# A change to a kernel

A Trainium2 kernel in raw Bass. Each change is traced through the code before it is run; then its result is given, and at the end why.

## The inputs

From the reference program:

~~~python
kernel_name = 'mk_cond_resid_d4_seqx_r4_0da226'
~~~

The reference program's inputs, by name, type and shape:

~~~text
x: float32 [2, 1024, 256]
cond_64: float32 [2, 64]
fside_16xSxS_0: float32 [16, 1024, 1024]
mask_BxS_bf1: bool [2, 1024]
mask_BxS_bk0: bool [2, 1024]
L0_cond_g_norm: float32 [256]
L0_cond_Wq: float32 [256, 1024]
L0_cond_Wkv: float32 [256, 128]
L0_cond_q_scale: float32 [64]
L0_cond_k_scale: float32 [64]
L0_cond_null_attn_bias: float32 [16]
L0_cond_w0: float32 [1, 256]
L0_cond_b0: float32 [256]
L0_cond_g0: float32 [256]
L0_cond_w1: float32 [256, 256]
L0_cond_b1: float32 [256]
L0_cond_g1: float32 [256]
L0_cond_w2: float32 [256, 16]
L0_cond_b2: float32 [16]
L0_cond_Wout: float32 [1024, 256]
L0_cond_g_out: float32 [256]
L1_cond_g_in: float32 [256]
L1_cond_null_attn_bias: float32 [16]
L1_cond_Wq: float32 [256, 1024]
L1_cond_Wkv: float32 [256, 128]
L1_cond_Wo: float32 [1024, 256]
L1_cond_g_out: float32 [256]
L2_cond_wt: float32 [8, 256]
L2_cond_wg: float32 [8, 64]
L2_cond_w_gate: float32 [8, 256, 128]
L2_cond_w_up: float32 [8, 256, 128]
L2_cond_w_down: float32 [8, 128, 256]
L2_cond_sw_gate: float32 [256, 256]
L2_cond_sw_up: float32 [256, 256]
L2_cond_sw_down: float32 [256, 256]
L3_cond_wt: float32 [8, 256]
L3_cond_wg: float32 [8, 64]
L3_cond_w_gate: float32 [8, 256, 128]
L3_cond_w_up: float32 [8, 256, 128]
L3_cond_w_down: float32 [8, 128, 256]
L3_cond_sw_gate: float32 [256, 256]
L3_cond_sw_up: float32 [256, 256]
L3_cond_sw_down: float32 [256, 256]
~~~

## The kernel

This version passes the check below. Parts that the changes do not touch are left out, as marked.

~~~python
import concourse.bass as bass
from concourse import mybir
from contextlib import ExitStack
F32 = mybir.dt.float32
F16 = mybir.dt.float16
I32 = mybir.dt.int32
U8 = mybir.dt.uint8
ALU = mybir.AluOpType
ACT = mybir.ActivationFunctionType
AX = mybir.AxisListType.X
P = 128
B, S, D = 2, 1024, 256
H, DH = 16, 64
INNER = H * DH
TILES = S // P
KC = D // P
HU = 4
HG = H // HU
UNITS = HG * B
STEPS = 2 * TILES
UW = HU * DH
E, M = 8, 128
SM = 256
G = 64
# ... lines 25 to 27 left out
WS = 256.0
# ... lines 29 to 32 left out
class Plan:
    def __init__(self):
        self.steps = STEPS * UNITS * HU
        self.groups = []
        self.first_group = []
# ... lines 38 to 42 left out
        self.first_group.append(len(self.groups))
    def tile(self, n):
        return (n // (UNITS * HU)) % TILES
    def layer(self, n):
        return n // (UNITS * HU * TILES)
    def unit(self, n):
# ... lines 49 to 54 stand in the diff
    plan = Plan()
    N = plan.steps
    ctx = ExitStack()
    with ctx:
        def sb(name, shape, dt=F32):
            return ctx.enter_context(nc.sbuf_tensor(name, shape, dt))
# ... lines 61 to 69 left out
        wkv = [sb(f"wkv{i}", [P, 2, KC, 2 * DH], F16) for i in range(2)]
        wo = [sb(f"wo{i}", [P, 2, INNER // P, D], F16) for i in range(2)]
        stage = sb("stage", [P, 2, 2048])
        k_a = [sb(f"k_a{i}", [P, B, S], F16) for i in range(2)]
        k_b = [sb(f"k_b{i}", [P, B, S], F16) for i in range(2)]
        v_s = [sb(f"v_s{i}", [P, B * TILES, 2, DH], F16) for i in range(2)]
# ... lines 76 to 81 left out
        xt = sb("xt", [P, 2, 2, B, KC, P], F16)
        xn = sb("xn", [P, B, D])
# ... lines 84 to 86 left out
        k_d = sb("k_d", [P, B, 2 * DH])
        k_sq = sb("k_sq", [P, B, DH])
        k_ss = sb("k_ss", [P, B])
# ... lines 90 to 97 stand in the diff
        d_null = sb("d_null", [P, HU])
        p_null = sb("p_null", [P, HU])
        denom = sb("denom", [P, HU])
        r_den = sb("r_den", [P, HU])
        o_null = sb("o_null", [P, HU, DH])
        o_raw = sb("o_raw", [P, HU, DH])
        o_n = sb("o_n", [P, HU, DH])
        ot_hi = sb("ot_hi", [P, UW], F16)
        ot_lo = sb("ot_lo", [P, UW], F16)
        y_acc = sb("y_acc", [P, B, D])
# ... lines 108 to 110 left out
        y_n = sb("y_n", [P, D])
        y_g = sb("y_g", [P, D])
        ident = sb("ident", [P, P])
        mhalf = sb("mhalf", [P, 16])
        k_scale = sb("k_scale", [P, DH])
# ... lines 116 to 122 stand in the diff
        kn_a = sb("kn_a", [P, 2], F16)
        kn_b = sb("kn_b", [P, 2], F16)
        g_in = [sb(f"g_in{i}", [P, KC]) for i in range(2)]
        g_out = [sb(f"g_out{i}", [P, D]) for i in range(2)]
        mask_words = probs[:, 0, :].bitcast(I32).rearrange("p (l n) -> p l n", l=2)
# ... lines 128 to 142 left out
        wt_n = sb("wt_n", [E, 2, D])
        wg_n = sb("wg_n", [E, 2, G])
        cond_n = sb("cond_n", [B, G])
        wt_s = sb("wt_s", [P, 2, 2, KC, E], F16)
# ... lines 147 to 153 stand in the diff
        gl = [sb(f"gl{i}", [P, CHUNK, E]) for i in range(6)]
        gm = [sb(f"gm{i}", [P, CHUNK]) for i in range(6)]
# ... lines 156 to 168 left out
        off_base, off_size, at = {}, {}, 0
# ... lines 170 to 173 left out
        tp = [pb(f"tp{i}", [P, 512]) for i in range(2)]
        op = pb("op", [P, 512])
        aux = pb("aux", [P, 512])
        def sems(part, names):
            return {name: sem(part + "_" + name) for name in names.split()}
        setup = sems("setup", """mhalf ident rel kn0 place ones penalty big pad nss nrinv nkd nt nka nkb
# ... lines 180 to 187 left out
        job_done = sem("job_done")
# ... lines 189 to 224 left out
        job_end = []
        for jn, (_, ends_, gain, per) in enumerate(jobs):
# ... lines 227 to 238 left out
        def load_job(eng, jn):
            if jn >= 2:
                eng.wait_ge(job_done, job_end[jn - 2])
# ... lines 242 to 244 left out
        def load_bias(eng, g):
            step, hg = g // HG, g % HG
            layer, t = step // TILES, step % TILES
            w = P * (t + 1)
            if g >= 2:
                eng.wait_ge(s["biased"], UNITS // HG * HU * (g - 1))
            if layer == 0:
                if step == 0:
                    eng.wait_ge(table_in[hg], 16)
                src = table[hg * HU:(hg + 1) * HU, :, (TILES - 1 - t) * P + P - 1:TILES * P + P - 1]\
                    .rearrange("h p j -> p h j")
            else:
                src = a["fside_16xSxS_0"][hg * HU:(hg + 1) * HU, t * P:(t + 1) * P, 0:w]\
                    .rearrange("h p j -> p h j")
            eng.dma_start(bias[:, g % 2, :, 0:w], src).then_inc(s_bias[g % 2], 16)
        HEAD_LOADS = 13
# ... lines 261 to 267 stand in the diff
            load_job(sp, 0)
            load_job(sp, 1)
# ... lines 270 to 275 left out
            for hg in range(HG):
                dst = bass.AP(table.tensor, hg * HU * P * (TAB + P), [[P * (TAB + P), HU], [TAB + P + 1, P], [1, TAB]])
                sp.dma_start(dst, tab[hg * HU:(hg + 1) * HU, :].unsqueeze(1).to_broadcast([HU, P, TAB]))\
                    .then_inc(table_in[hg], 16)
# ... lines 280 to 294 left out
        def _(pool):
# ... lines 296 to 320 left out
            def piece(n):
                jn, hi, lo, at_, w, gain, gc = pieces[n]
# ... lines 323 to 329 left out
                gp.tensor_tensor(lo, src, hi, ALU.subtract).then_inc(job_done, 1)
# ... lines 331 to 342 left out
            gp.tensor_scalar(null_r[:, :], null_r[:, :], 1e12, 1.0, ALU.min, ALU.mult).then_inc(setup["nrinv"], 1)
            rel_rstd(0)
            split_to(job_end[1])
            rel_rstd(1)
            split_to(job_end[2])
            for n in range(FIRST, LAST):
# ... lines 349 to 367 stand in the diff
                    if u >= 1:
                        pool.wait_ge(s["ot"], u)
# ... lines 370 to 380 stand in the diff
                    gp.tensor_scalar(q_r[:, :], q_r[:, :], 1e12 / WS, 1.0, ALU.min, ALU.mult).then_inc(s["q_r"], 1)
                g, at_g = divmod(n + 8, 2 * HU)
                if at_g == 0 and TILES * HG <= g < STEPS * HG:
# ... lines 384 to 388 left out
                if k == 3 and 0 <= m < NU:
                    u = m
# ... lines 391 to 396 stand in the diff
                    gp.tensor_tensor(denom[:, :], rows[:, u % 2, :], p_null[:, :], ALU.add).then_inc(s["denom"], 1)
                    if u >= 1:
                        pool.wait_ge(s["o_raw"], u)
                    gp.tensor_tensor(o_null[:, :, :], null_v[:, :].unsqueeze(1).to_broadcast([P, HU, DH]),
                                     p_null[:, :].unsqueeze(2).to_broadcast([P, HU, DH]), ALU.mult)\
                        .then_inc(s["o_null"], 1)
# ... lines 403 to 413 stand in the diff
                        gp.tensor_tensor(x_t, x_t, y_g[:, :], ALU.add).then_inc(s["x_new"], 1)
                if k == 1 and split[0] < job_end[9] and n >= 2 * HU * (2 * (pieces[split[0]][0] - 3) + 1):
                    split_to(split[0] + 1)
            split_to(job_end[9])
            pool.wait_ge(s["biased"], N)
# ... lines 419 to 425 left out
        def _(act):
            ac = nc.scalar
            for i, v in enumerate(("w0", "b0", "g0", "b1", "g1")):
                act.dma_start(rvec[:, i, :], bcast(a["L0_cond_" + v], D)).then_inc(s_in["rel"], 16)
            act.dma_start(k_scale[:, :], bcast(a["L0_cond_k_scale"], DH)).then_inc(s_in["head"], 16)
            act.dma_start(q_scale[:, :], bcast(a["L0_cond_q_scale"], DH)).then_inc(s_in["head"], 16)
            for i, pre in ((0, "L0_cond_"), (1, "L1_cond_")):
                act.dma_start(g_in[i][:, :], a[pre + ("g_norm" if i == 0 else "g_in")].rearrange("(k p) -> p k", p=P),
                              allow_slow_non_contiguous=True).then_inc(s_in["head"], 16)
                act.dma_start(g_out[i][:, :], bcast(a[pre + "g_out"], D)).then_inc(s_in["head"], 16)
# ... lines 436 to 450 left out
            for r in range(2):
                act.wait_ge(setup["z"], r + 1)
                ac.activation(re, rh, ACT.Exp, scale=-1.0).then_inc(setup["exp"], 1)
                for kc in range(KC):
                    act.wait_ge(setup["pt"], KC * r + kc + 1)
                    ac.activation(rht[:, kc, :, :].rearrange("p k n -> p (k n)"), sc[kc][:, :], ACT.Copy)\
                        .then_inc(setup["t"], 1)
            for n in range(FIRST, LAST):
                m, k = divmod(n, HU)
                i = n + 1
                if 0 <= i < N:
# ... lines 462 to 464 left out
                    if i >= 2:
                        act.wait_ge(s["pt"], plan.groups_done(i - 2))
                    if i % HU == 0 and u >= 2:
                        act.wait_ge(s["denom"], u - 1)
# ... lines 469 to 532 stand in the diff
                    if cn >= 2 and kc == 0:
                        act.wait_ge(f["gu"], EB * (cn - 1))
                    ac.activation(mx_hi[:, cn % 2, kc, :], bank[:, :], ACT.Copy).then_inc(f["xt_hi"], 1)
            def gate_exp(cn):
                act.wait_ge(f["shifted"], cn + 1)
                ac.activation(gl[1][:, :, :], gl[0][:, :, :], ACT.Exp).then_inc(f["exp"], 1)
            x_hi(0)
            gate_exp(0)
            for en in range(2 * CHUNKS * EB):
# ... lines 542 to 545 left out
                ac.activation(g_t, sc[en % 2][:, 0:512], ACT.Copy, scale=0.01 / WS).then_inc(f["tenth"], 1)
# ... lines 547 to 549 left out
                ac.activation(h_hi[:, en % 2, :], h_f[:, en % 2, :], ACT.Copy).then_inc(f["h_hi"], 1)
# ... lines 551 to 555 left out
        def _(dve):
# ... lines 557 to 627 left out
            for n in range(FIRST, LAST):
                m, k = divmod(n, HU)
                i = n + 2
                if 0 <= i < N:
# ... lines 632 to 635 left out
                    if i >= 2:
                        dve.wait_ge(s["probs"], i - 1)
# ... lines 638 to 645 left out
                    ve.tensor_tensor_reduce(out=biased[:, i % 2, 0:w], in0=sc[i % 2][:, 0:w],
                                            in1=bias[:, g % 2, i % HU, 0:w], scale=-1.0,
# ... lines 648 to 654 stand in the diff
                                     aux[:, 0:UW].rearrange("p (h d) -> p h d", h=HU),
                                     q_r[:, :].unsqueeze(2).to_broadcast([P, HU, DH]), ALU.mult).then_inc(s["q_nd"], 1)
                for T in range(STEPS):
# ... lines 658 to 664 stand in the diff
                            last = ve.bn_stats(st6[:, bt, :], x[:, tiles[bt], :])
                        link(last)
# ... lines 667 to 684 stand in the diff
                            dve.wait_ge(s["kv_r"], T + 1)
                            for bt in range(B):
                                last = ve.scalar_tensor_tensor(k_d[:, bt, 0:DH], kv_ps[:, bt, 0:DH],
                                                               k_r[:, bt:bt + 1], k_scale[:, :], ALU.mult, ALU.mult)
                            last.then_inc(s["kv_d"], 1)
# ... lines 690 to 707 stand in the diff
                    if u >= 2:
                        dve.wait_ge(s["d_null"], u - 1)
# ... lines 710 to 751 stand in the diff
                        .then_inc(s["q_ss"], 1)
# ... lines 753 to 763 stand in the diff
            def x_lo(cn):
                for kc, bank in enumerate((op, aux)):
                    dve.wait_ge(f["xt_hi"], KC * cn + kc + 1)
                    ve.tensor_tensor(mx_lo[:, cn % 2, kc, :], bank[:, :], mx_hi[:, cn % 2, kc, :], ALU.subtract)\
                        .then_inc(f["xt_lo"], 1)
            def over_e(t_):
                return t_[:, :].unsqueeze(2).to_broadcast([P, CHUNK, E])
            def gate_shift(cn):
# ... lines 772 to 778 left out
                ve.tensor_tensor(gl[0][:, :, :], gl[2][:, :, :], over_e(gm[0]), ALU.subtract).then_inc(f["shifted"], 1)
# ... lines 780 to 840 left out
        def _(pe):
            te = nc.tensor
            def three(out_, l_hi, l_lo, r_hi, r_lo, first, last):
                te.matmul(out_, l_hi, r_hi, start=first, stop=False)
                te.matmul(out_, l_hi, r_lo, start=False, stop=False)
                return te.matmul(out_, l_lo, r_hi, start=False, stop=last)
# ... lines 847 to 853 left out
            for l in range(2):
                for kc in range(KC):
                    at_ = (l * KC + kc) * E
# ... lines 857 to 860 left out
            for l in range(2):
                for b in range(B):
                    at_ = 64 + (l * B + b) * E
                    last = te.matmul(op[:, at_:at_ + E], cond_b[:, b, :], wg_t[:, l, :], start=True, stop=True)
            last.then_inc(setup["lg"], 1)
            for r in range(2):
                pe.wait_ge(setup["h"], r + 1)
                for kc in range(KC):
                    for k in range(TILES):
                        last = te.transpose(sc[kc][:, k * P:(k + 1) * P], rh[:, k, kc * P:(kc + 1) * P], ident[:, :])
                    last.then_inc(setup["pt"], 1)
# ... lines 872 to 888 left out
            def take_aux(*after):
                for sem_, value in free:
                    pe.wait_ge(sem_, value)
                free[:] = after
            def pv(gi):
                n, j0, nb = plan.groups[gi]
# ... lines 895 to 902 stand in the diff
                o_h = op[:, h * DH:(h + 1) * DH]
                for jj in range(nb):
                    j = j0 + jj
# ... lines 906 to 917 stand in the diff
                    if i == 0:
                        pe.wait_ge(setup["penalty"], 2)
                        pe.wait_ge(setup["mm"], 3)
                    if h == 0:
                        pe.wait_ge(s["q_dup"], u + 1)
                        pe.wait_ge(s["q_lo"], u + 1)
                        if u % UNITS == 0:
                            pe.wait_ge(s["k_lo"], u // UNITS + 1)
                    if i >= 2:
                        pe.wait_ge(s["biased"], i - 1)
                    cols = slice(h * P, (h + 1) * P)
                    w = P * (t + 1)
                    for c0 in range(0, w, 512):
                        cw = min(512, w - c0)
                        o_ = sc[i % 2][:, c0:c0 + cw]
                        te.matmul(o_, q_a[:, u % 2, cols], k_a[layer][:, bt, c0:c0 + cw], start=True, stop=False)
# ... lines 934 to 978 stand in the diff
                    pe.wait_ge(s["q_dup"], u + 1)
                    if u == 0:
                        pe.wait_ge(setup["big"], 1)
                    for h in range(HU):
                        cols = slice(h * P, (h + 1) * P)
                        te.matmul(aux[:, h:h + 1], q_a[:, u % 2, cols], kn_a[:, layer:layer + 1], start=True, stop=False)
# ... lines 985 to 1026 stand in the diff
                    take_aux((s["q_nd"], u + 1) if u < U0 else (s["q_na"], u - U0 + 1))
                    if hg == 0:
                        pe.wait_ge(s["xt_lo"], T + 1)
                        if T % TILES == 0:
                            pe.wait_ge(job_done, job_end[3 * layer])
                    for kc in range(KC):
                        cols = slice(hg * UW, (hg + 1) * UW)
                        last = three(aux[:, 0:UW], xt[:, T % 2, 0, bt, kc, :], xt[:, T % 2, 1, bt, kc, :],
# ... lines 1035 to 1040 stand in the diff
                    if cn == 0:
                        for sem_, value in free:
                            pe.wait_ge(sem_, value)
                        pe.wait_ge(s["x_new"], STEPS * B)
                    else:
                        pe.wait_ge(f["xt_lo"], KC * (cn - 1) + kc + 1)
# ... lines 1047 to 1053 left out
                    last.then_inc(f["xt"], 1)
            def logits(cn):
                layer = cn // CHUNKS
                pe.wait_ge(f["xt_lo"], KC * (cn + 1))
                for i_ in range(CHUNK):
                    cols = slice(i_ * P, (i_ + 1) * P)
# ... lines 1060 to 1081 left out
            def down(en):
# ... lines 1083 to 1090 left out
                for i_ in range(CHUNK):
                    if i_ % 2 == 0 and en >= 1:
                        pe.wait_ge(f["y"], CHUNK * (en - 1) + i_ + 2)
                    cols = slice(i_ * P, (i_ + 1) * P)
# ... lines 1095 to 1126 left out
~~~

## The check

Each version is built for the chip and then run in the instruction-level simulator with its race detector on. The run must end, and the outputs must be finite and agree with the reference within bounds. A version can fail by a data race, a semaphore race, a deadlock, NaN or inf, wrong values, a read of memory that it has not written, or a refusal by the build. The simulator fills memory that was never written with NaN and refuses most reads of bytes that still belong to an earlier tile.

## Change 1, to the kernel above

~~~diff
--- before.py
+++ after.py
@@ -49,6 +49,8 @@
         return n // HU
     def of(self, n):
         return range(self.first_group[n], self.first_group[n + 1])
+    def at(self, n):
+        return list(self.of(n)) if 0 <= n < self.steps else []
     def groups_done(self, n):
         return self.first_group[n + 1]
 def model(nc, a, out):
@@ -90,8 +92,8 @@
         k_r = sb("k_r", [P, B])
         biased = sb("biased", [P, 2, S])
         probs = sb("probs", [P, 2, S])
-        p_hi = sb("p_hi", [P, 3, 4 * P], F16)
-        p_lo = sb("p_lo", [P, 3, 4 * P], F16)
+        p_hi = sb("p_hi", [P, 4, 4 * P], F16)
+        p_lo = sb("p_lo", [P, 4, 4 * P], F16)
         neg_null = sb("neg_null", [P, 2, HU])
         neg_max = sb("neg_max", [P, 2, HU])
         rows = sb("rows", [P, 2, HU])
@@ -116,7 +118,7 @@
         q_scale = sb("q_scale", [P, DH])
         null_b = [sb(f"null_b{i}", [P, H]) for i in range(2)]
         null_k = sb("null_k", [P, DH])
-        null_kd = sb("null_kd", [P, 2, 2 * DH])
+        null_kd = p_hi[:, 0, :].bitcast(F32).rearrange("p (l n) -> p l n", l=2)
         null_v = sb("null_v", [P, DH])
         null_sq = sb("null_sq", [P, DH])
         null_r = sb("null_r", [P, 1])
@@ -147,7 +149,7 @@
         wt_f = sb("wt_f", [P, 2, KC, E])
         wg_t = sb("wg_t", [G, 2, E])
         cond_t = sb("cond_t", [G, B])
-        cond_b = sb("cond_b", [G, B, P])
+        cond_b = p_lo[0:G, 0, :].bitcast(F32).rearrange("p (b n) -> p b n", b=B)
         lg_half = sb("lg_half", [P, 2, B, E])
         place = sb("place", [P, E])
         mx_hi, mx_lo = (t_[:, :, :].rearrange("p a (k n) -> p a k n", k=KC) for t_ in (k_a[0], k_b[0]))
@@ -261,7 +263,7 @@
         NU = N // HU
         U0 = NU // 2
         STEP_N = UNITS * HU
-        FIRST, LAST = -16, N + 8
+        FIRST, LAST = -20, N + 8
         block = ctx.enter_context(nc.Block())
         @block.sync
         def _(sp):
@@ -349,19 +351,19 @@
                 m, k = divmod(n, HU)
                 for T in range(STEPS):
                     n0 = T * STEP_N
-                    if n == n0 - 15:
+                    if n == n0 - 18:
                         pool.wait_ge(s["x_st"], T + 1)
                         link(gp.tensor_scalar(rstd[:, :], mv[:, :, 1], EPS, 0.0, ALU.add, ALU.add))
                         gp.tensor_tensor(rstd[:, :], rstd[:, :], mhalf[:, 0:B], ALU.pow).then_inc(s["x_rs"], 1)
-                    if n == n0 - 9 and T < TILES:
+                    if n == n0 - 12 and T < TILES:
                         pool.wait_ge(s["kv_act"], 3 * (T + 1))
                         link(gp.tensor_tensor(k_r[:, :], k_ss[:, :], mhalf[:, 0:B], ALU.pow))
                         gp.tensor_scalar(k_r[:, :], k_r[:, :], 1e12 / WS, 1.0, ALU.min, ALU.mult)\
                             .then_inc(s["kv_r"], 1)
-                    if n == n0 - 7 and T < TILES:
+                    if n == n0 - 10 and T < TILES:
                         pool.wait_ge(s["kv_d"], T + 1)
                         gp.tensor_copy(k_d[:, :, DH:2 * DH], k_d[:, :, 0:DH]).then_inc(s["k_dup"], 1)
-                if k == 0 and 1 <= m <= NU:
+                if k == 1 and 1 <= m <= NU:
                     u = m - 1
                     pool.wait_ge(s["o_raw"], u + 1)
                     pool.wait_ge(s["r_den"], u + 1)
@@ -370,11 +372,11 @@
                     gp.tensor_tensor(o_n[:, :, :], o_raw[:, :, :],
                                      r_den[:, :].unsqueeze(2).to_broadcast([P, HU, DH]), ALU.mult)\
                         .then_inc(s["o_n"], 1)
-                if k == 0 and 0 <= m + 1 < NU:
-                    u = m + 1
+                if k == 3 and 0 <= m + 2 < NU:
+                    u = m + 2
                     pool.wait_ge(s["q_hi"], u + 1)
                     gp.tensor_copy(q_a[0:DH, u % 2, :], q_b[0:DH, u % 2, :]).then_inc(s["q_dup"], 1)
-                if k == 2 and 0 <= m + 2 < U0:
+                if k == 1 and 0 <= m + 2 < U0:
                     u = m + 2
                     pool.wait_ge(s["q_ss"], u + 1)
                     link(gp.tensor_tensor(q_r[:, :], q_ss[:, :], mhalf[:, 0:HU], ALU.pow))
@@ -391,6 +393,8 @@
                     pool.wait_ge(s["probs"], HU * (u + 1))
                     gp.tensor_tensor(d_null[:, :], neg_max[:, u % 2, :], neg_null[:, u % 2, :], ALU.subtract)\
                         .then_inc(s["d_null"], 1)
+                if k == 0 and 1 <= m <= NU:
+                    u = m - 1
                     pool.wait_ge(s["p_null"], u + 1)
                     if u >= 1:
                         pool.wait_ge(s["r_den"], u)
@@ -403,11 +407,11 @@
                 for p_ in range(STEPS * B):
                     T, bt = divmod(p_, B)
                     mu = T * UNITS + (HG - 1) * B + bt
-                    if n == HU * (mu + 1) + 3:
+                    if n == HU * (mu + 2):
                         pool.wait_ge(s["y_st"], p_ + 1)
                         link(gp.tensor_scalar(y_rs[:, :], y_mv[:, 1:2], EPS, 0.0, ALU.add, ALU.add))
                         gp.tensor_tensor(y_rs[:, :], y_rs[:, :], mhalf[:, 0:1], ALU.pow).then_inc(s["y_rs"], 1)
-                    if n == HU * (mu + 2) + 1:
+                    if n == HU * (mu + 2) + 2:
                         pool.wait_ge(s["y_n"], p_ + 1)
                         link(gp.tensor_tensor(y_g[:, :], y_n[:, :], g_out[T // TILES][:, :], ALU.mult))
                         x_t = x[:, bt * TILES + T % TILES, :]
@@ -469,64 +473,69 @@
                     ac.activation(probs[:, i % 2, 0:w], biased[:, i % 2, 0:w], ACT.Exp,
                                   bias=neg_max[:, u % 2, i % HU:i % HU + 1], scale=-1.0,
                                   accum_out=rows[:, u % 2, i % HU:i % HU + 1]).then_inc(s["probs"], 1)
-                for T in range(STEPS):
-                    n0 = T * STEP_N
-                    layer, t = divmod(T, TILES)
-                    if n == n0 - 13:
-                        act.wait_ge(s["xt"], T + 1)
-                        if T >= 2:
-                            act.wait_ge(s["q_proj"], UNITS * (T - 1))
-                        ac.activation(xt[:, T % 2, 0, :, :, :].rearrange("p b c n -> p (b c n)"), aux[:, :], ACT.Copy)\
-                            .then_inc(s["xt_hi"], 1)
-                    if n == n0 - 9:
-                        act.wait_ge(s["kv"], T + 1)
-                        kv_ps = aux[:, 0:B * 2 * DH].rearrange("p (b n) -> p b n", b=B)
-                        if layer == 0:
-                            for bt in range(B):
-                                ac.activation(k_sq[:, bt, :], kv_ps[:, bt, 0:DH], ACT.Square,
-                                              accum_out=k_ss[:, bt:bt + 1]).then_inc(s["kv_act"], 1)
-                        else:
-                            for i_ in range(2):
-                                ac.activation(k_d[:, :, i_ * DH:(i_ + 1) * DH], kv_ps[:, :, 0:DH], ACT.Copy,
-                                              scale=1.0 / WS).then_inc(s["kv_act"], 1)
-                        ac.activation(v_s[layer][:, t::TILES, 0, :], kv_ps[:, :, DH:2 * DH], ACT.Copy, scale=1.0 / WS)\
-                            .then_inc(s["kv_act"], 1)
-                    if n == n0 - 5:
-                        act.wait_ge(s["kt"], T + 1)
-                        ac.activation(k_a[layer][:, :, t * P:(t + 1) * P],
-                                      aux[:, 0:B * P].rearrange("p (b n) -> p b n", b=B), ACT.Copy)\
-                            .then_inc(s["k_hi"], 1)
-                if k == 0 and 0 <= m + 1 < NU:
-                    u = m + 1
+                if k == 3 and 0 <= m + 2 < NU:
+                    u = m + 2
                     act.wait_ge(s["q_t"], u + 1)
                     if u >= 2:
                         act.wait_ge(s["scores"], HU * (u - 1))
                     ac.activation(q_b[0:DH, u % 2, :], aux[0:DH, :], ACT.Copy).then_inc(s["q_hi"], 1)
-                if k == 3 and 0 <= m < NU:
-                    u = m
+                if k == 0 and 1 <= m <= NU:
+                    u = m - 1
                     act.wait_ge(s["d_null"], u + 1)
                     if u >= 1:
                         act.wait_ge(s["o_null"], u)
                     ac.activation(p_null[:, :], d_null[:, :], ACT.Exp).then_inc(s["p_null"], 1)
-                if 0 <= n < N:
-                    for gi in plan.of(n):
-                        nb = plan.groups[gi][2]
-                        act.wait_ge(s["pt"], gi + 1)
-                        if gi >= 3:
-                            act.wait_ge(s["pv"], gi - 2)
-                        ac.activation(p_hi[:, gi % 3, 0:nb * P], tp[gi % 2][:, 0:nb * P], ACT.Copy)\
-                            .then_inc(s["p_hi"], 1)
-                if k == 1 and 0 <= m - 1 < NU:
-                    u = m - 1
-                    act.wait_ge(s["ot"], u + 1)
-                    ac.activation(ot_hi[:, :], aux[:, 0:UW], ACT.Copy).then_inc(s["ot_hi"], 1)
-                if k == 2 and 0 <= m + 2 < NU:
+                if k == 1 and 0 <= m + 2 < NU:
                     u = m + 2
                     act.wait_ge(s["q_proj"], u + 1)
                     if u < U0:
                         ac.activation(q_sq[:, :], aux[:, 0:UW], ACT.Square).then_inc(s["q_sq"], 1)
                     else:
                         ac.activation(q_n[:, :], aux[:, 0:UW], ACT.Copy, scale=DH ** -0.5 / WS).then_inc(s["q_na"], 1)
+                def small():
+                    for T in range(STEPS):
+                        n0 = T * STEP_N
+                        layer, t = divmod(T, TILES)
+                        if n == n0 - 16:
+                            act.wait_ge(s["xt"], T + 1)
+                            if T >= 2:
+                                act.wait_ge(s["q_proj"], UNITS * (T - 1))
+                            ac.activation(xt[:, T % 2, 0, :, :, :].rearrange("p b c n -> p (b c n)"), aux[:, :], ACT.Copy)\
+                                .then_inc(s["xt_hi"], 1)
+                        if n == n0 - 12:
+                            act.wait_ge(s["kv"], T + 1)
+                            kv_ps = aux[:, 0:B * 2 * DH].rearrange("p (b n) -> p b n", b=B)
+                            if layer == 0:
+                                for bt in range(B):
+                                    ac.activation(k_sq[:, bt, :], kv_ps[:, bt, 0:DH], ACT.Square,
+                                                  accum_out=k_ss[:, bt:bt + 1]).then_inc(s["kv_act"], 1)
+                            else:
+                                for i_ in range(2):
+                                    ac.activation(k_d[:, :, i_ * DH:(i_ + 1) * DH], kv_ps[:, :, 0:DH], ACT.Copy,
+                                                  scale=1.0 / WS).then_inc(s["kv_act"], 1)
+                            ac.activation(v_s[layer][:, t::TILES, 0, :], kv_ps[:, :, DH:2 * DH], ACT.Copy, scale=1.0 / WS)\
+                                .then_inc(s["kv_act"], 1)
+                        if n == n0 - 8:
+                            act.wait_ge(s["kt"], T + 1)
+                            ac.activation(k_a[layer][:, :, t * P:(t + 1) * P],
+                                          aux[:, 0:B * P].rearrange("p (b n) -> p b n", b=B), ACT.Copy)\
+                                .then_inc(s["k_hi"], 1)
+                    if k == 2 and 0 <= m - 1 < NU:
+                        u = m - 1
+                        act.wait_ge(s["ot"], u + 1)
+                        ac.activation(ot_hi[:, :], aux[:, 0:UW], ACT.Copy).then_inc(s["ot_hi"], 1)
+                now = plan.at(n)
+                for j in range(max(1, len(now))):
+                    if j < len(now):
+                        gi = now[j]
+                        nb = plan.groups[gi][2]
+                        act.wait_ge(s["pt"], gi + 1)
+                        if gi >= 4:
+                            act.wait_ge(s["pv"], gi - 3)
+                        ac.activation(p_hi[:, gi % 4, 0:nb * P], tp[gi % 2][:, 0:nb * P], ACT.Copy)\
+                            .then_inc(s["p_hi"], 1)
+                    if j == 0:
+                        small()
             def x_hi(cn):
                 for kc, bank in enumerate((op, aux)):
                     act.wait_ge(f["xt"], KC * cn + kc + 1)
@@ -648,7 +657,15 @@
                                             scalar=neg_null[:, u % 2, i % HU:i % HU + 1],
                                             op0=ALU.add, op1=ALU.min,
                                             accum_out=neg_max[:, u % 2, i % HU:i % HU + 1]).then_inc(s["biased"], 1)
-                if k == 3 and 0 <= m + 2 < U0:
+                if k == 1 and 1 <= m <= NU:
+                    u = m - 1
+                    dve.wait_ge(s["denom"], u + 1)
+                    ve.reciprocal(r_den[:, :], denom[:, :]).then_inc(s["r_den"], 1)
+                    dve.wait_ge(s["o_null"], u + 1)
+                    dve.wait_ge(s["pv"], plan.groups_done(n - 2))
+                    ve.tensor_tensor(o_raw[:, :, :], op[:, 0:UW].rearrange("p (h d) -> p h d", h=HU),
+                                     o_null[:, :, :], ALU.add).then_inc(s["o_raw"], 1)
+                if k == 2 and 0 <= m + 2 < U0:
                     u = m + 2
                     dve.wait_ge(s["q_r"], u + 1)
                     ve.tensor_tensor(q_n[:, :].rearrange("p (h d) -> p h d", h=HU),
@@ -658,7 +675,7 @@
                     n0 = T * STEP_N
                     layer, t = divmod(T, TILES)
                     tiles = [bt * TILES + t for bt in range(B)]
-                    if n == n0 - 15:
+                    if n == n0 - 18:
                         if layer == 1:
                             dve.wait_ge(s["x_new"], B * (T - TILES + 1))
                         for bt in range(B):
@@ -667,18 +684,13 @@
                         for bt in range(B):
                             last = ve.bn_aggr(mv[:, bt, :], st6[:, bt, :])
                         last.then_inc(s["x_st"], 1)
-                    if n == n0 - 14:
+                    if n == n0 - 17:
                         dve.wait_ge(s["x_rs"], T + 1)
                         for bt in range(B):
                             last = ve.tensor_scalar(xn[:, bt, :], x[:, tiles[bt], :], mv[:, bt, 0:1],
                                                     rstd[:, bt:bt + 1], ALU.subtract, ALU.mult)
                         last.then_inc(s["xn"], 1)
-                    if n == n0 - 13:
-                        dve.wait_ge(s["xt_hi"], T + 1)
-                        ve.tensor_tensor(xt[:, T % 2, 1, :, :, :].rearrange("p b c n -> p (b c n)"), aux[:, :],
-                                         xt[:, T % 2, 0, :, :, :].rearrange("p b c n -> p (b c n)"), ALU.subtract)\
-                            .then_inc(s["xt_lo"], 1)
-                    if n == n0 - 8:
+                    if n == n0 - 11:
                         kv_ps = aux[:, 0:B * 2 * DH].rearrange("p (b n) -> p b n", b=B)
                         dve.wait_ge(s["kv_act"], 3 * (T + 1))
                         if layer == 0:
@@ -690,18 +702,12 @@
                         ve.scalar_tensor_tensor(v_s[layer][:, t::TILES, 1, :], kv_ps[:, :, DH:2 * DH], 1.0 / WS,
                                                 v_s[layer][:, t::TILES, 0, :], ALU.mult, ALU.subtract)\
                             .then_inc(s["kv_v"], 1)
-                    if n == n0 - 5:
-                        dve.wait_ge(s["k_hi"], T + 1)
-                        cols = slice(t * P, (t + 1) * P)
-                        ve.tensor_tensor(k_b[layer][0:DH, :, cols],
-                                         aux[0:DH, 0:B * P].rearrange("p (b n) -> p b n", b=B),
-                                         k_a[layer][0:DH, :, cols], ALU.subtract).then_inc(s["k_lo"], 1)
-                if k == 0 and 0 <= m + 1 < NU:
-                    u = m + 1
+                if k == 3 and 0 <= m + 2 < NU:
+                    u = m + 2
                     dve.wait_ge(s["q_hi"], u + 1)
                     ve.tensor_tensor(q_a[DH:P, u % 2, :], aux[0:DH, :], q_b[0:DH, u % 2, :], ALU.subtract)\
                         .then_inc(s["q_lo"], 1)
-                if k == 1 and 0 <= m + 1 < NU:
+                if k == 0 and 0 <= m + 1 < NU:
                     u = m + 1
                     hg = (u % UNITS) // B
                     dve.wait_ge(s["q_null"], u + 1)
@@ -710,42 +716,50 @@
                     ve.scalar_tensor_tensor(neg_null[:, u % 2, :], aux[:, 0:HU], -1.0,
                                             null_b[u // U0][:, hg * HU:(hg + 1) * HU], ALU.mult, ALU.subtract)\
                         .then_inc(s["null"], 1)
-                if k == 2 and 0 <= m - 1 < NU:
-                    u = m - 1
-                    bt = u % B
-                    dve.wait_ge(s["y"], u + 1)
-                    if (u % UNITS) // B == 0:
-                        T = u // UNITS
-                        if T >= 1:
-                            dve.wait_ge(s["y_n"], B * (T - 1) + bt + 1)
-                        ve.tensor_scalar(y_acc[:, bt, :], aux[:, 0:D], 1.0 / WS, None, ALU.mult).then_inc(s["y_acc"], 1)
-                    else:
-                        dve.wait_ge(s["y_acc"], u - 1)
-                        ve.scalar_tensor_tensor(y_acc[:, bt, :], aux[:, 0:D], 1.0 / WS, y_acc[:, bt, :],
-                                                ALU.mult, ALU.add).then_inc(s["y_acc"], 1)
-                def o_evict():
-                    u = m - 1
-                    dve.wait_ge(s["denom"], u + 1)
-                    ve.reciprocal(r_den[:, :], denom[:, :]).then_inc(s["r_den"], 1)
-                    dve.wait_ge(s["o_null"], u + 1)
-                    dve.wait_ge(s["pv"], plan.groups_done(n - 1))
-                    ve.tensor_tensor(o_raw[:, :, :], op[:, 0:UW].rearrange("p (h d) -> p h d", h=HU),
-                                     o_null[:, :, :], ALU.add).then_inc(s["o_raw"], 1)
-                if 0 <= n < N:
-                    for gi in plan.of(n):
+                def small():
+                    for T in range(STEPS):
+                        n0 = T * STEP_N
+                        layer, t = divmod(T, TILES)
+                        if n == n0 - 16:
+                            dve.wait_ge(s["xt_hi"], T + 1)
+                            ve.tensor_tensor(xt[:, T % 2, 1, :, :, :].rearrange("p b c n -> p (b c n)"), aux[:, :],
+                                             xt[:, T % 2, 0, :, :, :].rearrange("p b c n -> p (b c n)"), ALU.subtract)\
+                                .then_inc(s["xt_lo"], 1)
+                        if n == n0 - 8:
+                            dve.wait_ge(s["k_hi"], T + 1)
+                            cols = slice(t * P, (t + 1) * P)
+                            ve.tensor_tensor(k_b[layer][0:DH, :, cols],
+                                             aux[0:DH, 0:B * P].rearrange("p (b n) -> p b n", b=B),
+                                             k_a[layer][0:DH, :, cols], ALU.subtract).then_inc(s["k_lo"], 1)
+                    if k == 2 and 0 <= m - 1 < NU:
+                        u = m - 1
+                        dve.wait_ge(s["ot_hi"], u + 1)
+                        ve.tensor_tensor(ot_lo[:, :], aux[:, 0:UW], ot_hi[:, :], ALU.subtract).then_inc(s["ot_lo"], 1)
+                    if k == 3 and 0 <= m - 1 < NU:
+                        u = m - 1
+                        bt = u % B
+                        dve.wait_ge(s["y"], u + 1)
+                        if (u % UNITS) // B == 0:
+                            T = u // UNITS
+                            if T >= 1:
+                                dve.wait_ge(s["y_n"], B * (T - 1) + bt + 1)
+                            ve.tensor_scalar(y_acc[:, bt, :], aux[:, 0:D], 1.0 / WS, None, ALU.mult)\
+                                .then_inc(s["y_acc"], 1)
+                        else:
+                            dve.wait_ge(s["y_acc"], u - 1)
+                            ve.scalar_tensor_tensor(y_acc[:, bt, :], aux[:, 0:D], 1.0 / WS, y_acc[:, bt, :],
+                                                    ALU.mult, ALU.add).then_inc(s["y_acc"], 1)
+                now = plan.at(n)
+                for j in range(max(1, len(now))):
+                    if j < len(now):
+                        gi = now[j]
                         nb = plan.groups[gi][2]
                         dve.wait_ge(s["p_hi"], gi + 1)
-                        ve.tensor_tensor(p_lo[:, gi % 3, 0:nb * P], tp[gi % 2][:, 0:nb * P],
-                                         p_hi[:, gi % 3, 0:nb * P], ALU.subtract).then_inc(s["p_lo"], 1)
-                        if k == 0 and m >= 1 and gi == plan.first_group[n]:
-                            o_evict()
-                elif n == N:
-                    o_evict()
-                if k == 1 and 0 <= m - 1 < NU:
-                    u = m - 1
-                    dve.wait_ge(s["ot_hi"], u + 1)
-                    ve.tensor_tensor(ot_lo[:, :], aux[:, 0:UW], ot_hi[:, :], ALU.subtract).then_inc(s["ot_lo"], 1)
-                if k == 2 and 0 <= m + 2 < U0:
+                        ve.tensor_tensor(p_lo[:, gi % 4, 0:nb * P], tp[gi % 2][:, 0:nb * P],
+                                         p_hi[:, gi % 4, 0:nb * P], ALU.subtract).then_inc(s["p_lo"], 1)
+                    if j == 0:
+                        small()
+                if k == 1 and 0 <= m + 2 < U0:
                     u = m + 2
                     dve.wait_ge(s["q_sq"], u + 1)
                     ve.reduce_sum(q_ss[:, :], q_sq[:, :].rearrange("p (h d) -> p h d", h=HU), AX)\
@@ -753,11 +767,11 @@
                 for p_ in range(STEPS * B):
                     T, bt = divmod(p_, B)
                     mu = T * UNITS + (HG - 1) * B + bt
-                    if n == HU * (mu + 1) + 3:
+                    if n == HU * (mu + 2):
                         dve.wait_ge(s["y_acc"], mu + 1)
                         link(ve.bn_stats(y_st[:, :], y_acc[:, bt, :]))
                         ve.bn_aggr(y_mv[:, :], y_st[:, :]).then_inc(s["y_st"], 1)
-                    if n == HU * (mu + 2):
+                    if n == HU * (mu + 2) + 1:
                         dve.wait_ge(s["y_rs"], p_ + 1)
                         ve.tensor_scalar(y_n[:, :], y_acc[:, bt, :], y_mv[:, 0:1], y_rs[:, 0:1],
                                          ALU.subtract, ALU.mult).then_inc(s["y_n"], 1)
@@ -895,8 +909,9 @@
                 layer, h = plan.layer(n), n % HU
                 bt = plan.unit(n) % B
                 nk = plan.tile(n) + 1
-                if gi == plan.first_group[n] and h == 0 and n > 0:
-                    pe.wait_ge(s["o_raw"], plan.unit(n))
+                u = plan.unit(n)
+                if gi == plan.first_group[n] and h == 0 and u >= 1:
+                    pe.wait_ge(s["o_raw"], u)
                 if gi == plan.first_group[n] and plan.unit(n) % UNITS == 0 and h == 0:
                     pe.wait_ge(s["kv_v"], plan.unit(n) // UNITS + 1)
                 pe.wait_ge(s["p_lo"], gi + 1)
@@ -906,12 +921,12 @@
                     v_hi = v_s[layer][:, bt * TILES + j, 0, :]
                     v_lo = v_s[layer][:, bt * TILES + j, 1, :]
                     cols = slice(jj * P, (jj + 1) * P)
-                    last = three(o_h, p_hi[:, gi % 3, cols], p_lo[:, gi % 3, cols], v_hi, v_lo,
+                    last = three(o_h, p_hi[:, gi % 4, cols], p_lo[:, gi % 4, cols], v_hi, v_lo,
                                  j == 0, j == nk - 1)
                 last.then_inc(s["pv"], 1)
             for n in range(FIRST, LAST):
                 m, k = divmod(n, HU)
-                i = n + 2
+                i = n + 3
                 if 0 <= i < N:
                     layer, t, u = plan.layer(i), plan.tile(i), plan.unit(i)
                     bt, h = u % B, i % HU
@@ -934,45 +949,15 @@
                         last = te.matmul(o_, q_b[:, u % 2, cols], k_b[layer][:, bt, c0:c0 + cw],
                                          start=False, stop=True)
                     last.then_inc(s["scores"], 1)
-                for T in range(STEPS):
-                    n0 = T * STEP_N
-                    layer, t = divmod(T, TILES)
-                    if n == n0 - 13:
-                        take_aux((s["xt_lo"], T + 1))
-                        pe.wait_ge(s["xn"], T + 1)
-                        for bt in range(B):
-                            for kc in range(KC):
-                                at_ = (bt * KC + kc) * P
-                                last = te.transpose(aux[:, at_:at_ + P], xn[:, bt, kc * P:(kc + 1) * P], ident[:, :])
-                        last.then_inc(s["xt"], 1)
-                    if n == n0 - 9:
-                        take_aux((s["kv_v"], T + 1))
-                        pe.wait_ge(s["xt_lo"], T + 1)
-                        if t == 0:
-                            pe.wait_ge(job_done, job_end[3 * layer + 1])
-                        for bt in range(B):
-                            for kc in range(KC):
-                                last = three(aux[:, bt * 2 * DH:(bt + 1) * 2 * DH],
-                                             xt[:, T % 2, 0, bt, kc, :], xt[:, T % 2, 1, bt, kc, :],
-                                             wkv[layer][:, 0, kc, :], wkv[layer][:, 1, kc, :],
-                                             kc == 0, kc == KC - 1)
-                        last.then_inc(s["kv"], 1)
-                    if n == n0 - 5:
-                        take_aux((s["k_lo"], T + 1))
-                        if layer == 0:
-                            pe.wait_ge(s["k_dup"], T + 1)
-                        for bt in range(B):
-                            last = te.transpose(aux[:, bt * P:(bt + 1) * P], k_d[:, bt, :], ident[:, :])
-                        last.then_inc(s["kt"], 1)
-                if k == 0 and 0 <= m + 1 < NU:
-                    u = m + 1
+                if k == 3 and 0 <= m + 2 < NU:
+                    u = m + 2
                     take_aux((s["q_lo"], u + 1))
                     if u >= U0:
                         pe.wait_ge(s["q_na"], u - U0 + 1)
                     for h in range(HU):
                         last = te.transpose(aux[0:DH, h * P:(h + 1) * P], q_n[:, h * DH:(h + 1) * DH], ident[:, :])
                     last.then_inc(s["q_t"], 1)
-                if k == 1 and 0 <= m + 1 < NU:
+                if k == 0 and 0 <= m + 1 < NU:
                     u = m + 1
                     layer = u // U0
                     take_aux((s["null"], u + 1))
@@ -985,42 +970,7 @@
                         last = te.matmul(aux[:, h:h + 1], q_b[:, u % 2, cols], kn_b[:, layer:layer + 1],
                                          start=False, stop=True)
                     last.then_inc(s["q_null"], 1)
-                if k == 2 and 0 <= m - 1 < NU:
-                    u = m - 1
-                    layer, hg = u // U0, (u % UNITS) // B
-                    take_aux((s["y_acc"], u + 1))
-                    if u % U0 == 0:
-                        pe.wait_ge(job_done, job_end[3 * layer + 2])
-                    for cc in range(UW // P):
-                        rows_ = hg * (UW // P) + cc
-                        last = three(aux[:, 0:D], ot_hi[:, cc * P:(cc + 1) * P], ot_lo[:, cc * P:(cc + 1) * P],
-                                     wo[layer][:, 0, rows_, :], wo[layer][:, 1, rows_, :],
-                                     cc == 0, cc == UW // P - 1)
-                    last.then_inc(s["y"], 1)
-                if 0 <= n < N:
-                    for gi in plan.of(n):
-                        _, j0, nb = plan.groups[gi]
-                        pe.wait_ge(s["probs"], n + 1)
-                        if gi >= 2:
-                            pe.wait_ge(s["p_lo"], gi - 1)
-                        for jj in range(nb):
-                            j = j0 + jj
-                            last = te.transpose(tp[gi % 2][:, jj * P:(jj + 1) * P],
-                                                probs[:, n % 2, j * P:(j + 1) * P], ident[:, :])
-                        last.then_inc(s["pt"], 1)
-                        if gi >= 1:
-                            pv(gi - 1)
-                elif n == N:
-                    pv(len(plan.groups) - 1)
-                if k == 1 and 0 <= m - 1 < NU:
-                    u = m - 1
-                    take_aux((s["ot_lo"], u + 1))
-                    pe.wait_ge(s["o_n"], u + 1)
-                    o_f = o_n[:, :, :].rearrange("p h d -> p (h d)")
-                    for cc in range(UW // P):
-                        last = te.transpose(aux[:, cc * P:(cc + 1) * P], o_f[:, cc * P:(cc + 1) * P], ident[:, :])
-                    last.then_inc(s["ot"], 1)
-                if k == 2 and 0 <= m + 2 < NU:
+                if k == 1 and 0 <= m + 2 < NU:
                     u = m + 2
                     layer = u // U0
                     T, hg, bt = u // UNITS, (u % UNITS) // B, u % B
@@ -1035,6 +985,73 @@
                                      wq[layer][:, 0, kc, cols], wq[layer][:, 1, kc, cols],
                                      kc == 0, kc == KC - 1)
                     last.then_inc(s["q_proj"], 1)
+                def small():
+                    for T in range(STEPS):
+                        n0 = T * STEP_N
+                        layer, t = divmod(T, TILES)
+                        if n == n0 - 16:
+                            take_aux((s["xt_lo"], T + 1))
+                            pe.wait_ge(s["xn"], T + 1)
+                            for bt in range(B):
+                                for kc in range(KC):
+                                    at_ = (bt * KC + kc) * P
+                                    last = te.transpose(aux[:, at_:at_ + P], xn[:, bt, kc * P:(kc + 1) * P], ident[:, :])
+                            last.then_inc(s["xt"], 1)
+                        if n == n0 - 12:
+                            take_aux((s["kv_v"], T + 1))
+                            pe.wait_ge(s["xt_lo"], T + 1)
+                            if t == 0:
+                                pe.wait_ge(job_done, job_end[3 * layer + 1])
+                            for bt in range(B):
+                                for kc in range(KC):
+                                    last = three(aux[:, bt * 2 * DH:(bt + 1) * 2 * DH],
+                                                 xt[:, T % 2, 0, bt, kc, :], xt[:, T % 2, 1, bt, kc, :],
+                                                 wkv[layer][:, 0, kc, :], wkv[layer][:, 1, kc, :],
+                                                 kc == 0, kc == KC - 1)
+                            last.then_inc(s["kv"], 1)
+                        if n == n0 - 8:
+                            take_aux((s["k_lo"], T + 1))
+                            if layer == 0:
+                                pe.wait_ge(s["k_dup"], T + 1)
+                            for bt in range(B):
+                                last = te.transpose(aux[:, bt * P:(bt + 1) * P], k_d[:, bt, :], ident[:, :])
+                            last.then_inc(s["kt"], 1)
+                    if k == 2 and 0 <= m - 1 < NU:
+                        u = m - 1
+                        take_aux((s["ot_lo"], u + 1))
+                        pe.wait_ge(s["o_n"], u + 1)
+                        o_f = o_n[:, :, :].rearrange("p h d -> p (h d)")
+                        for cc in range(UW // P):
+                            last = te.transpose(aux[:, cc * P:(cc + 1) * P], o_f[:, cc * P:(cc + 1) * P], ident[:, :])
+                        last.then_inc(s["ot"], 1)
+                    if k == 3 and 0 <= m - 1 < NU:
+                        u = m - 1
+                        layer, hg = u // U0, (u % UNITS) // B
+                        take_aux((s["y_acc"], u + 1))
+                        if u % U0 == 0:
+                            pe.wait_ge(job_done, job_end[3 * layer + 2])
+                        for cc in range(UW // P):
+                            rows_ = hg * (UW // P) + cc
+                            last = three(aux[:, 0:D], ot_hi[:, cc * P:(cc + 1) * P], ot_lo[:, cc * P:(cc + 1) * P],
+                                         wo[layer][:, 0, rows_, :], wo[layer][:, 1, rows_, :],
+                                         cc == 0, cc == UW // P - 1)
+                        last.then_inc(s["y"], 1)
+                now, before = plan.at(n), plan.at(n - 1)
+                for j in range(max(1, len(now), len(before))):
+                    if j < len(now):
+                        gi = now[j]
+                        _, j0, nb = plan.groups[gi]
+                        pe.wait_ge(s["probs"], n + 1)
+                        if gi >= 2:
+                            pe.wait_ge(s["p_lo"], gi - 1)
+                        for jj in range(nb):
+                            last = te.transpose(tp[gi % 2][:, jj * P:(jj + 1) * P],
+                                                probs[:, n % 2, (j0 + jj) * P:(j0 + jj + 1) * P], ident[:, :])
+                        last.then_inc(s["pt"], 1)
+                    if j < len(before):
+                        pv(before[j])
+                    if j == 0:
+                        small()
             def x_t(cn):
                 ch = cn % CHUNKS
                 for kc, bank in enumerate((op, aux)):
~~~

### Trace

1. Hunks in order.
- `Plan.at(n)` returns the groups of step n, or an empty list.
- `p_hi`, `p_lo` grow from 3 to 4 slots of [P, 512] F16.
- `null_kd` becomes an F32 view of `p_hi[:, 0, :]`; `cond_b` an F32 view of `p_lo[0:G, 0, :]`.
- `FIRST` goes from -16 to -20.
- Pool: per-T stages move to n0-18, -12, -10; `o_n` to k==1; `q_dup` to k==3 (u=m+2); `q_r` to k==1; `denom`/`o_null` split off to k==0 (u=m-1); `y_rs`, `x_new` one step later.
- ACT: `q_hi` k==3, `p_null` k==0, `q_sq`/`q_na` k==1; `small()` holds `xt_hi` (n0-16), `kv_act` (-12), `k_hi` (-8), `ot_hi` (k==2); `p_hi` uses gi % 4, waits `pv` ≥ gi-3.
- DVE: `r_den`/`o_raw` at k==1; `q_nd` k==2; `x_st` -18, `xn` -17, `kv_d`/`kv_v` -11; `q_lo` k==3; `null` k==0; `small()`; `q_ss` k==1; y stages one later.
- PE: scores at i = n+3; `q_t` k==3, `q_null` k==0, `q_proj` k==1; `small()` holds `xt`, `kv`, `kt`, `ot` (k==2), `y` (k==3); `pv` runs one step behind the transposes.

2. Numbers. N = 16·8·4 = 512, NU = 128, U0 = 64, STEP_N = 32. A slot holds 4·P columns, so tiles t ≥ 4 have two groups per step. All n0 offsets -16, -12, -8 fall on k==0.

3. Views and space. 512 F16 make 256 F32: `null_kd` is [P,2,128], `cond_b` is [64,2,128], both the old shapes. Growth is 2 KiB, removal 2 KiB. `cond_b` is read by PE setup matmuls; `p_lo` slot 0 is written after `p_hi` ≥ 1, after `pt` ≥ 1, which a later PE transpose increments. The Trainium skill, "TensorE: Matmul & The Clock Gate", states that matmuls end in program order, so this closes. `null_kd`'s readers are left out.

4. Does the score buffer hold with i = n+3? PE at n waits `biased` ≥ i-1 = n+2, meaning index n+1, which DVE issues at step n-1 (i = n+2). That needs `probs` ≥ n from ACT step n-2. Neither needs PE step n. `sc[i % 2]` is free once index i-2 is read, which this wait covers.

5. Does the q chain arrive in time? Unit u's first score is at n = 4u-3 (k==1). `q_proj` n=4u-7, `q_sq`, `q_ss`, `q_r` the same step, `q_nd` 4u-6, `q_t`/`q_hi`/`q_dup`/`q_lo` 4u-5, `q_null`/`null` 4u-4, `biased` for index 4u at 4u-2. For u=0 at T=0: `xt` at -16, `kv` -12, `kt` -8, `q_proj` -7. `k_lo` (n0-8) precedes the score at n0-3. The `q_b` overwrite waits `scores` ≥ 4(u-1); index 4u-5 is issued at n=4u-8, before.

6. The `aux` chain in PE order per unit: k0 `q_null` (freed by `null`), then a T-stage in `small()`; k1 `q_proj` (`q_nd`); k2 `ot` (`ot_lo`); k3 `q_t` (`q_lo`), then `y` (`y_acc`). At n0-12, `kv` is freed by `kv_v` at DVE n0-11; PE's `q_proj` at n0-11 waits it. Ahead of `kv_v` in that DVE step stand `biased` (score from PE n0-12), `o_raw` (`pv` from PE n0-12) and `kv_r` (Pool n0-12): none needs PE n0-11. PE's `ot` at k2 waits `q_nd`, which DVE issues before its `p_lo` loop, and `o_n` from Pool k1. No cycle appears.

7. `p_hi` slots. ACT writes gi after `pv` ≥ gi-3, meaning group gi-4 is done. PE order with two groups a0,a1 and previous b0,b1: T(a0), pv(b0), small, T(a1), pv(b1). For gi=a0, gi-4 belongs to step n-2, run at PE n-1; for a1 likewise. For the 1→2 change (groups g-1 | g, g+1), gi=g+1 needs g-3, run two steps back. T(a1) waits `p_lo` of b1, from DVE n-1. Last trip: n=N runs `pv` of step N-1. Slots and counts agree.

8. `o_raw` reads `op`. At n=4m+1, `groups_done(n-2)` covers step 4m-1, the last head of u=m-1, whose `pv` runs at PE n=4m. The next unit's `pv` (h=0, PE n=4m+1) waits `o_raw` ≥ m. DVE issues `o_raw` before its loop, after `biased` whose score came at PE 4m. For m=NU the index is N-1, valid. The bank is shared in turn.

9. `rows` and `neg_max`. ACT at n=4u-1 waits `denom` ≥ u-1, given at Pool n=4u-4. `d_null` stays at k3; ACT `p_null` at k0 waits `o_null` ≥ u, given four steps earlier. Ordered, no cycle.

10. Does PE's `y` have an order after `ot_lo`? It reads `ot_hi` and `ot_lo` and prints only `take_aux((s["y_acc"], u + 1))` and the `job_done` wait. In the old order `ot` (k1) was the previous `aux` user, so `free` held `(ot_lo, u+1)` and `y` waited on it directly. Now at k3 `q_t` for m+2 runs first: its `take_aux` waits `free` = `(ot_lo, m)` and sets `(q_lo, m+3)`. PE has therefore already waited on `ot_lo` ≥ u+1 when `y` issues. At the tail, m = 126..128, `q_t` is absent and `y` itself waits `ot_lo`. Both cases close.

11. Overwrite of `ot_hi`: ACT waits `ot` ≥ u+1, a PE transpose after `y` of u-1 in matmul order; DVE's read of the older `ot_hi` precedes `ot_lo`, which PE waited on. `q_sq` rewrite follows `q_proj`, which follows `q_nd`, `q_r`, `q_ss` of the prior unit. For `q_n`, `q_proj` follows `q_t` of the prior unit on PE. In layer 1, `kt` reads `k_d` after the `aux` chain passed `kv_v`, which waited `kv_act`.

12. y stages. `y_acc` for mu is at n=4mu+7, `y_st` and `y_rs` at 4mu+8, `y_n` 4mu+9, `x_new` 4mu+10. Last mu = 127 gives 518 < LAST = 520. Shared `y_mv`, `y_rs`, `y_n`: the next p_ starts at 4mu+12. Is `y_n` rewritten before Pool reads it? The new write waits `y_rs` p_+2, which Pool issues after its `y_g` read, behind a `link`. The `y_acc` restart for bt=1 (u=8T+1, n=32T+11) waits `y_n` of mu=8T-1, issued at 32T+5. Layer 1's `x_st` needs `x_new` from eight tiles earlier.

13. Same-engine neighbours. DVE `bn_stats` of `y_acc` at 4mu+8 waits `y_acc` ≥ mu+1. `neg_null` at n=4u-4 waits `d_null` ≥ u-1, from Pool n=4u-5; `neg_max` slot writes at 4u-2 follow it. Pool's `x_rs` at n0-18 (k2) follows `x_st`; `mv` reuse is 32 steps apart, behind DVE's wait for `xt_hi`, which follows `xt` and so PE's wait for `xn`. ACT's read of `tp` after `aux` work waits `pt`. `d_null` rewrite for u+1 follows `denom` u on Pool, which waited `p_null`.

14. Weighing. No printed line leaves a cycle or an unordered pair. The riskiest new accesses are `y`'s read of `ot_lo`, closed by the `take_aux` in `q_t`, and the `p_hi` slot-0 alias, whose setup readers are left out, though `q_null` consumes `kn_a` long before. The forecast is a pass.

Verdict before the run: it passes the check (chance of passing: 66 in 100).

### Result

The version passed the check.

## Why change 1 passed

A near version failed with a data race:

~~~text
PsumBankConflict: PSUM bank conflict (core 0): PE WRITE(op) and the earlier DVE READ(op) both use PSUM bank 6, partitions 0-31, and nothing orders them: the earlier instruction is DVE instruction #132 and engine PE is only synchronized with DVE instructions through #128.
Prior Instruction I-9302 : DVE TensorTensor wait:S[attn_pv]>=4 out=[dt.float32@o_raw_set:[[256, 128], [1, 256]]] in=[dt.float32@op_set:[[512, 128], [1, 256]], dt.float32@o_null_set:[[256, 128], [1, 256]]] op=AluOpType.add  update:S[attn_o_raw]++1
[cut]
~~~

From that version to this one:

~~~diff
--- before.py
+++ after.py
@@ -664,5 +664,5 @@
                     dve.wait_ge(s["o_null"], u + 1)
                     dve.wait_ge(s["pv"], plan.groups_done(n - 2))
-                    ve.tensor_tensor(o_raw[:, :, :], op[:, (u % 2) * UW:(u % 2 + 1) * UW].rearrange("p (h d) -> p h d", h=HU),
+                    ve.tensor_tensor(o_raw[:, :, :], op[:, 0:UW].rearrange("p (h d) -> p h d", h=HU),
                                      o_null[:, :, :], ALU.add).then_inc(s["o_raw"], 1)
                 if k == 2 and 0 <= m + 2 < U0:
@@ -911,10 +911,10 @@
                 nk = plan.tile(n) + 1
                 u = plan.unit(n)
-                if gi == plan.first_group[n] and h == 0 and u >= 2:
-                    pe.wait_ge(s["o_raw"], u - 1)
+                if gi == plan.first_group[n] and h == 0 and u >= 1:
+                    pe.wait_ge(s["o_raw"], u)
                 if gi == plan.first_group[n] and plan.unit(n) % UNITS == 0 and h == 0:
                     pe.wait_ge(s["kv_v"], plan.unit(n) // UNITS + 1)
                 pe.wait_ge(s["p_lo"], gi + 1)
-                o_h = op[:, (u % 2) * UW + h * DH:(u % 2) * UW + (h + 1) * DH]
+                o_h = op[:, h * DH:(h + 1) * DH]
                 for jj in range(nb):
                     j = j0 + jj
~~~

The tightest spot is `op`, a `[P, 512]` tile that the message places in one PSUM bank (bank 6). With `pv` now one step behind the transposes, DVE's `o_raw` read for unit u-1 and PE's first `pv` of unit u both fall in step n = 4u+1. Two waits make them take turns. DVE waits `s["pv"]` ≥ `plan.groups_done(n - 2)`, which covers every write of unit u-1. PE waits `pe.wait_ge(s["o_raw"], u)` for `u >= 1` before it writes unit u.

The near version gave each unit a half, `(u % 2) * UW`, and loosened the wait to `u - 1` for `u >= 2`. Unit 1's `pv` then had no `o_raw` wait at all. I-9302, waiting `attn_pv` ≥ 4, is unit 0's read; the PE instruction is cut from the message, but in the printed lines the one write to `op` left unordered with that read is the first `pv` of unit 1, whose `p_lo` wait reaches only DVE's previous step; the next `pv` waits for a `p_lo` that DVE issues after the read. That fits "synchronized ... through #128" against #132.

The rule comes from the Trainium skill, "PSUM — Partial Sum Buffer", which states that two engines collide on one bank and quadrant even at disjoint columns, with an error status and mostly wrong reads. The message likewise names the conflict by bank and by partitions 0-31, not by columns. On the chip: not run.

The trace in hindsight. Step 8 decided it: it paired the `pv` wait on DVE with PE's `o_raw` ≥ m wait and closed on the bank being shared in turn. Step 14 ranked `ot_lo` and the alias above this spot, where the near version broke.

Step 12 is false in part: "the next p_ starts at 4mu+12" holds for bt=0 only; after bt=1 (mu = 8T+7) the next mu is 8T+14, so it starts at 4mu+36.

Left-out lines carried step 2 (group sizes), step 3 and step 14 (`null_kd` readers) and step 12 (`link`). The pass settles the `null_kd` alias doubt for the simulator only.

To carry over. When a schedule shift puts a DVE read of a PSUM tile and the next unit's matmuls into the same step, check that PE waits for that very read; two column halves of one bank are not a double buffer.
